# A change to a kernel

A Trainium2 kernel in raw Bass. Each change is traced through the code before it is run; then its result is given, and at the end why.

## The inputs

From the reference program:

~~~python
kernel_name = 'mk_early_fusion_d1_tok_img768_r4_f15a4a'
~~~

The reference program's inputs, by name, type and shape:

~~~text
x: float32 [64, 3, 224, 224]
txt: float32 [64, 128, 192]
L0_tok_ln_gamma: float32 [3840]
L0_tok_ln_beta: float32 [3840]
L0_tok_W: float32 [3840, 192]
L0_tok_b: float32 [192]
L0_attn_norm_scale: float32 [192]
L0_attn_norm_bias: float32 [192]
L0_attn_W_attn: float32 [192, 576]
L0_attn_b_attn: float32 [576]
L0_attn_W_proj: float32 [192, 192]
L0_attn_b_proj: float32 [192]
L0_attn_sinks: float32 [12]
L0_attn_rezero: float32 [1]
L0_ffn_slots: float32 [64, 192]
L0_ffn_scale: float32 [64]
L0_ffn_fc1_weight: float32 [64, 192, 768]
L0_ffn_fc1_bias: float32 [64, 768]
L0_ffn_fc2_weight: float32 [64, 768, 192]
L0_ffn_fc2_bias: float32 [64, 192]
L0_ffn_norm_weight: float32 [192]
~~~

## The kernel

This version passes the check below. Parts that the changes do not touch are left out, as marked.

~~~python
from contextlib import ExitStack
import concourse.bass as bass
from concourse import mybir
F32 = mybir.dt.float32
BF16 = mybir.dt.bfloat16
ACT = mybir.ActivationFunctionType
ALU = mybir.AluOpType
AX = mybir.AxisListType
B = 64
C = 3
IMG = 224
PATCH = 16
GRID = IMG // PATCH
D = 192
HALF = D // 2
TXT = 128
PATCHES = GRID * GRID
T = PATCHES + TXT
TILE = PATCHES // 2
KP = PATCH * PATCH * 5 * C
ROWS = C * (PATCH + 2)
WIN2 = 9
EPS = 1e-5
NH = 12
HD = D // NH
PAIR = HD // 2
PARTS = 3
K_PART = [0, 0, 0, 1, 1, 2]
Q_PART = [0, 1, 2, 0, 1, 0]
SLOTS = len(K_PART)
SINK_ROW = SLOTS * HD
MAX_ROW = SINK_ROW + PARTS
STACK = MAX_ROW + PARTS
KEYS = T + 1
KTILES = [(0, 128, 0), (128, 128, 127), (256, KEYS - 256, 255)]
QTILES = [(0, 68), (68, 128), (196, 128)]
TTILES = [(0, TILE), (TILE, TILE), (2 * TILE, TXT)]
GROUPS = [(TILE, 0, 2), (TXT, 2, 3)]
STRIP = 32
EMBED_AT = [0, 5, 1, 0, 2, 0, 0, 0, 1, 0, 0, 4,
            1, 1, 1, 1, 1, 0, 0, 0, 0, 0, 0, 0]
EXPC = 295
MASKED = -1e30
NS = 64
F = 768
FC = F // 128
SQ, SE = 2, 2
GROUP = 4
SC, BK4, BK5, BK6, BK7 = 0, 4, 5, 6, 7
def early_fusion_kernel(nc, x, txt, gamma, beta, W, bias, nscale, nbias, Wa, ba, Wproj, bp, sinks, rezero, slots, scale,
                        fc1, b1, fc2, b2, nw, ident_c, causal_c, cos_c, sin_c, mult_c, out):
    himg = nc.dram_tensor("residual_image", (B // GROUP, TILE, GROUP, 2, D), F32, kind="Internal").ap()
    htxt = nc.dram_tensor("residual_text", (B // GROUP, TXT, GROUP, D), F32, kind="Internal").ap()
    cscr = nc.dram_tensor("combine_weights", (B // GROUP, 2, NS, GROUP // 2, T), F32, kind="Internal").ap()
    oscr = nc.dram_tensor("expert_outputs", (B, NS, D), F32, kind="Internal").ap()
    with ExitStack() as ctx:
        def sb(name, shape, dt=F32, c=ctx):
            return c.enter_context(nc.sbuf_tensor(name, shape, dt))
        ps = ctx.enter_context(nc.psum_tensor("ps", [128, 8, 512], F32))
        ident = sb("ident", [128, 128])
        y_all = sb("y_all", [HALF + 1, 2, NS, B])
        with ExitStack() as layers:
            window_w = sb("window_w", [2 * ROWS, WIN2, D + 1], F32, layers)
# ... lines 64 to 75 left out
            with ExitStack() as work:
                def tmp(name, shape, dt=F32):
                    return work.enter_context(nc.sbuf_tensor(name, shape, dt))
                xw = tmp("xw", [2 * ROWS, GRID, IMG])
                xw_cols = xw[:].rearrange("p i (j w) -> p (i j) w", w=PATCH)[:, :, 0:WIN2]
                xp = tmp("xp", [2 * ROWS, WIN2, PATCHES])
                strips, per_strip = tmp("strips", [128, PATCHES]), tmp("per_strip", [128, 1])
                xsq = tmp("xsq", [2 * ROWS, WIN2, PATCHES])
                h_new = [tmp(f"h_new{i}", [128, 3, D]) for i in range(2)]
                h_held = tmp("h_held", [128, 3, D])
                h1 = tmp("h1", [128, 3, D])
                xhat = tmp("xhat", [128, 3, D])
                z = tmp("z", [128, 3, D])
# ... lines 89 to 119 left out
                RUN = PATCH * 5 * C
                LEAD = 5 * C
                TAPS = 11 * LEAD
                EDGE = [1, 0, 2, 1, 1]
                MOVED = [0, 0, 0, 1, 2]
# ... lines 125 to 144 left out
                class Signal:
                    def __init__(self, name, per):
                        self.sem, self.per = work.enter_context(nc.semaphore(name)), per
                    def wait(self, engine, batch, k=None, apart=False):
                        k = self.per if k is None else k
                        if isinstance(batch, int):
                            if batch < 0:
                                return
                            if batch >= B:
                                batch, k = B - 1, self.per
                        if apart:
                            engine.wait_ge(prepared, 1)
                        engine.wait_ge(self.sem, batch * self.per + k)
                x_in = Signal("x_in", 16 * 10)
                txt_in, held, c_out = (
                    Signal(n, 16) for n in ("txt_in", "held", "c_out"))
                stack_in = Signal("stack_in", 16 * 24)
                h_out = Signal("h_out", 16 * 2)
                max_in = [Signal(f"max_in{g}", 16) for g in range(2)]
                embed_mm, strips_mm, squares_mm, xt_mm, v_mm, yt_mm, proj_mm = (
                    Signal(n, 1) for n in ("embed_mm", "strips_mm", "squares_mm", "xt_mm", "v_mm", "yt_mm", "proj_mm"))
                zt_mm, l_mm, lt_mm, ct_mm, d_mm, ym_mm = (
                    Signal(n, 1) for n in ("zt_mm", "l_mm", "lt_mm", "ct_mm", "d_mm", "ym_mm"))
                s_mm, st_mm = (
                    Signal(n, NH) for n in ("s_mm", "st_mm"))
                mt_mm, qk_mm = (
                    Signal(n, 2) for n in ("mt_mm", "qk_mm"))
                pv_mm, yr_mm = (
                    Signal(n, 3) for n in ("pv_mm", "yr_mm"))
                sq_ready, strips_ready, xt_ready, v_ready, yt_ready, zt_ready, zs_ready = (
                    Signal(n, 1) for n in ("sq_ready", "strips_ready", "xt_ready", "v_ready", "yt_ready", "zt_ready", "zs_ready"))
                l_scaled, ce_ready, de_ready, ct_ready, ym_ready = (
                    Signal(n, 1) for n in ("l_scaled", "ce_ready", "de_ready", "ct_ready", "ym_ready"))
                exp_ready = Signal("exp_ready", NH)
                pv_ready = Signal("pv_ready", 3)
                p1_ready, p2_ready = (
                    Signal(n, 2) for n in ("p1_ready", "p2_ready"))
# ... lines 182 to 194 left out
                def sems(*names):
                    return (work.enter_context(nc.semaphore(n)) for n in names)
# ... lines 197 to 205 left out
                def vector_row(v):
                    return v.rearrange("(o d) -> o d", o=1)
                def load_shift(engine, n):
                    src = W.rearrange("(r q s c) d -> s c r q d", r=PATCH, s=5, c=C)[n]
                    lo, hi, dr = {3: (0, PATCH - 1, 1), 4: (1, PATCH, -1)}.get(n, (0, PATCH, 0))
                    for copy, k, q0, nq in ((0, EDGE[n], 0, WIN2 - EDGE[n]), (1, 0, WIN2 - EDGE[n], PATCH - WIN2 + EDGE[n])):
                        rows = spread[n][copy:2 * ROWS:2]
                        for c in range(C):
                            engine.dma_start(rows[C * lo + c:C * (hi - 1) + c + 1:C, k:k + nq], src[c, lo + dr:hi + dr, q0:q0 + nq]
                                             ).then_inc(w_in[n], 16)
                        if n >= 3:
                            at, r = (C * PATCH, 0) if n == 3 else (C * PATCH + C, PATCH - 1)
                            engine.dma_start(rows[at:at + C, k:k + nq], src[:, r, q0:q0 + nq]).then_inc(w_in[n], 16)
                W_PIECES = [6, 6, 6, 8, 8]
                def load_taps(engine, dst, src, signal):
                    n = TAPS - 2 * LEAD - 2
                    for copy, j, first in ((0, 2 * LEAD, 0), (1, 0, 7 * LEAD)):
                        for v, (lo, hi, dr) in enumerate(((0, PATCH, 0), (0, PATCH - 1, 1), (1, PATCH, -1))):
                            engine.dma_start(dst[copy:2 * ROWS:2][C * lo:C * hi, v, j:j + n],
                                             bass.AP(src.tensor, src.offset + RUN * (lo + dr) + first, [[RUN, hi - lo], [1, C], [1, n]])
                                             ).then_inc(signal, 16)
                        for v, at, r in ((1, C * PATCH, 0), (2, C * PATCH + C, PATCH - 1)):
                            engine.dma_start(dst[copy:2 * ROWS:2][at:at + C, v, j:j + n],
                                             bass.AP(src.tensor, src.offset + RUN * r + first, [[1, C], [1, n]])
                                             ).then_inc(signal, 16)
                TAP_PIECES = 10
                def tap(t, n, q):
                    j = LEAD * (q - EDGE[n] + 2) + C * n
                    return t[:, MOVED[n], j:j + 1]
                def run(step, engine):
                    for b in range(-3, B + 1):
                        step(b, b % 2)
                def has(batch):
                    return not isinstance(batch, int) or 0 <= batch < B
                block = work.enter_context(nc.Block())
                @block.sync
                def _(sp):
                    def one(t):
                        return t if isinstance(t, slice) else bass.ds(t, 1)
# ... lines 245 to 257 left out
                    def stack(b, i, p, side):
                        st, which = ((qst[i], Q_PART), (kst[i], K_PART))[side]
                        for slot in range(SLOTS):
                            if which[slot] == p:
                                for e in range(SE):
                                    rows = slice(SE * slot + e, SINK_ROW, SE * SLOTS)
                                    dst = st[rows] if side == 0 else st[rows, :, 1:KEYS]
                                    sp.dma_start(dst, part[p][:, side, e, :]).then_inc(stack_in.sem, 16)
                    def prepare():
                        sp.wait_ge(cleared, 1)
                        load_shift(sp, 0)
                        sp.wait_ge(pool_cleared, 1)
                        load_taps(sp, gains, gamma, gains_in)
                        for n in (1, 2):
                            sp.wait_ge(cleared, n + 1)
                            load_shift(sp, n)
                        sp.wait_ge(image_cleared, 1)
                    def place_rows():
                        sp.wait_ge(prepared, 1)
                        sp.wait_ge(pool_prepared, 1)
                        sp.wait_ge(bias_rows, 1)
                        sp.dma_start(wqk[HALF:HALF + 1, 0], brow).then_inc(placed, 16)
                        sp.dma_start(wv[HALF:HALF + 1, 0], bvrow).then_inc(placed, 16)
                        for i in range(2):
                            sp.dma_start(kst[i][SINK_ROW:MAX_ROW, :, 0:1], sink_p[:],
                                         allow_slow_non_contiguous=True).then_inc(placed, 16)
                    def step(b, i):
# ... lines 285 to 317 left out
                        if has(b):
                            h1_ready.wait(sp, b)
                            h_out.wait(sp, b - 1)
                            g, q = divmod(b, GROUP)
                            sp.dma_start(himg[g, :, q], h1[0:TILE, 0:2]).then_inc(h_out.sem, 16)
                            sp.dma_start(htxt[g, :, q], h1[:, 2]).then_inc(h_out.sem, 16)
                    prepare()
# ... lines 325 to 328 left out
                def _(pe):
                    def embed(b, n):
                        if n == 0:
                            xp_ready.wait(pe, b)
                            h1_ready.wait(pe, b - 3)
                        half, q = divmod(n, WIN2)
                        mm = pe.matmul(ps[0:TILE, BK7, half * (D + 1):(half + 1) * (D + 1)],
                                       xp[:, q, TILE * half:TILE * (half + 1)], window_w[:, q, :],
                                       start=(q == 0), stop=(q == WIN2 - 1))
                        if n == 2 * WIN2 - 1:
                            mm.then_inc(embed_mm.sem, 1)
                    def square_strips(b, columns):
                        if columns[0] == 0:
                            sq_ready.wait(pe, b)
                            v_ready.wait(pe, b - 1)
                            zt_ready.wait(pe, b - 3)
                        for q in columns:
                            s = q % 4
                            mm = pe.matmul(ps[STRIP * s:STRIP * (s + 1), BK4, 0:PATCHES],
                                           window_w[:, q, D:D + 1].broadcast_to((2 * ROWS, STRIP)),
                                           xsq[:, q, :], start=(q < 4), stop=(q + 4 >= WIN2),
                                           skip_group_check=True)
                        if q == WIN2 - 1:
                            mm.then_inc(strips_mm.sem, 1)
                    def square_sums(b):
                        strips_ready.wait(pe, b)
                        for half in range(2):
                            col = 2 * (D + 1) + half
                            mm = pe.matmul(ps[0:TILE, BK7, col:col + 1], strips[:, TILE * half:TILE * (half + 1)],
                                           per_strip[:], start=True, stop=True)
                        mm.then_inc(squares_mm.sem, 1)
                    def scores(b, i, h):
                        bank = SC + 2 * (h % 2)
                        if h == 0:
                            stack_in.wait(pe, b)
                        if h < 2:
                            rope_ready.wait(pe, b + 1, h + 1)
                        else:
                            max_ready.wait(pe, b, h - 1)
                        for q, bk, col in ((2, bank, 0), (0, bank + 1, 0), (1, bank + 1, QTILES[0][1] + 1)):
                            q0, nq = QTILES[q]
                            keys = q0 + nq + 1
                            mm = pe.matmul(ps[0:nq, bk, col:col + keys], qst[i][0:MAX_ROW, h, q0:q0 + nq],
                                           kst[i][0:MAX_ROW, h, 0:keys], start=True, stop=True)
                        mm.then_inc(s_mm.sem, 1)
                    def scores_t(b, i, h):
# ... lines 375 to 391 left out
                        pe.matmul(ps[:, bank + 1, c2:EXPC], causal[:], ident_b[:, 0:EXPC - c2], start=False,
                                  stop=True).then_inc(st_mm.sem, 1)
                    def values(b, i, g, k):
                        if k == 0:
                            exp_ready.wait(pe, b, 4 * g + 4)
                            if g == 0:
                                v_ready.wait(pe, b)
                                de_ready.wait(pe, b - 1)
                            else:
# ... lines 401 to 410 left out
                    def token_values(b, tiles):
                        for t in tiles:
                            k0, nk, _ = KTILES[t]
                            for c in range(2):
                                k = HALF + 1 - c
                                mm = pe.matmul(ps[0:nk, (BK6, BK6, BK4)[t], D * (t % 2):D * (t % 2) + D],
                                               xt[0:k, c, k0:k0 + nk], wv[0:k, c, :], start=(c == 0), stop=(c == 1))
                            if t == 2:
                                mm.then_inc(v_mm.sem, 1)
                    def turn(dst_banks, src, n_src=None):
                        for c in range(2):
                            for t, (t0, nt) in enumerate(TTILES):
                                mm = pe.transpose(ps[0:HALF, dst_banks[c], t0:t0 + nt],
                                                  src[0:nt, t, HALF * c:HALF * (c + 1)], ident[0:nt, 0:nt])
                        return mm
                    def maxima(b, g):
                        for q, (q0, nq) in enumerate(QTILES):
                            mm = pe.transpose(ps[0:PARTS * NH // 2, (BK6, BK5)[g], :].bitcast(BF16)[:, q0:q0 + nq],
                                              mpart[g][0:nq, q].rearrange("p a h -> p (a h)"), ident_b[0:nq, 0:nq])
                        mm.then_inc(mt_mm.sem, 1)
# ... lines 431 to 460 left out
                    def step(b, i):
                        moe, att, mid, front = has(b - 1), has(b), has(b + 1), has(b + 2)
                        todo = list(range(2 * WIN2)) if front else []
                        for h in range(NH):
                            if att:
                                scores(b, i, h)
                            if mid and h == 0:
                                xt_ready.wait(pe, b + 1)
                                yt_ready.wait(pe, b - 1)
                                token_values(b + 1, (0, 1))
                            if mid and h == 1:
# ... lines 472 to 475 left out
                            if moe and h == 3:
                                z_ready.wait(pe, b - 1)
                                v_ready.wait(pe, b + 1)
                                h1_ready.wait(pe, b - 1)
                                turn((BK5, BK4), z).then_inc(zt_mm.sem, 1)
                            if moe and h in (7, 8):
                                zt_ready.wait(pe, b - 1)
                                for t in (0, 1) if h == 7 else (2,):
                                    t0, nt = TTILES[t]
                                    for c in range(2):
                                        mm = pe.matmul(ps[0:nt, BK5, NS * t:NS * (t + 1)], zt[:, c, t0:t0 + nt],
                                                       slots_t[:, c, :], start=(c == 0), stop=(c == 1))
                                if h == 8:
                                    mm.then_inc(l_mm.sem, 1)
                            if front and h in (5, 6):
                                square_strips(b + 2, range(4) if h == 5 else range(4, WIN2))
                            if att and h == 8:
                                v_ready.wait(pe, b + 1, apart=True)
                                mpart_ready.wait(pe, b, 1)
                                maxima(b, 0)
                            if moe and h == 10:
                                mt_ready[0].wait(pe, b, apart=True)
                                l_scaled.wait(pe, b - 1)
                                for t, (t0, nt) in enumerate(TTILES):
                                    mm = pe.transpose(ps[0:NS, BK6, t0:t0 + nt], logit[0:nt, t, :], ident[0:nt, 0:nt])
                                mm.then_inc(lt_mm.sem, 1)
                        for h in range(NH):
# ... lines 503 to 509 left out
                            if att and h == 2:
                                l_scaled.wait(pe, b - 1, apart=True)
                                mpart_ready.wait(pe, b, 2)
                                maxima(b, 1)
                            if att and h in (5, 6, 7, 9, 10, 11):
                                values(b, i, h // 4 - 1, (h - 1) % 4)
                            if moe and h == 6:
                                zt_ready.wait(pe, b - 1, apart=True)
                                c_ready.wait(pe, b - 1)
                                for t, (t0, nt) in enumerate(TTILES):
                                    mm = pe.transpose(ps[0:NS, BK4, t0:t0 + nt], lexp[0:nt, t, :], ident[0:nt, 0:nt])
                                mm.then_inc(ct_mm.sem, 1)
                            if moe and h == 8:
                                ct_ready.wait(pe, b - 1, apart=True)
                                dn_ready.wait(pe, b - 1)
                                for t, (t0, nt) in enumerate(TTILES):
# ... lines 526 to 589 left out
                def _(act):
                    def fn(out_, in_, f, **kw):
                        return nc.scalar.activation(out_, in_, f, **kw)
                    def split(b, which, done):
                        src, dst, need = ((rot, part[0], rot_ready), (rest, part[1], rest_ready))[which]
                        for side in range(2):
                            need.wait(act, b, side + 1)
                            if side == 0:
                                stack_in.wait(act, b - 1)
                            fn(dst[:, side], src[:, side], ACT.Copy).then_inc(done.sem, 1)
                    def store_maxima(b, i, g):
                        mt_ready[g].wait(act, b)
                        st_mm.wait(act, b - 2)
                        act.dma_start(qst[i][MAX_ROW:STACK, NH // 2 * g:NH // 2 * (g + 1), :], mt[g][:]
                            ).then_inc(max_in[g].sem, 16)
                    def prepare():
# ... lines 606 to 631 left out
                        for q in range(WIN2):
                            last = fn(spread[0][:, q], spread[0][:, q], ACT.Copy, scale=tap(gains, 0, q))
                        last.then_inc(first_scaled, 1)
                        act.wait_ge(bias_added, 1)
                        for c in range(2):
                            fn(wa[:, c, :], wa[:, c, :], ACT.Copy, scale=ns[:, c:c + 1])
                        act.drain()
                        for side in range(2):
                            for e in range(2):
                                for c in range(2):
                                    src = wa[:, c, D * side:D * side + D].rearrange("p (h i e) -> p i h e", h=NH, e=2)[:, :, :, e]
                                    fn(wqk[0:HALF, c, 2 * side + e, :].rearrange("p (i h) -> p i h", h=NH), src, ACT.Copy,
                                       scale=0.25 if side == 0 else 1.0)
                        fn(wv[0:HALF], wa[:, :, 2 * D:3 * D], ACT.Copy).then_inc(qkv_scaled, 1)
                        act.wait_ge(prepared, 1)
                        act.wait_ge(pool_prepared, 1)
                    def step(b, i):
# ... lines 649 to 651 left out
                        if mid:
                            v_mm.wait(act, b + 1)
                            fn(vaug[1 - i][:, 0:2, :, 0:HD], ps[:, BK6, 0:2 * D].rearrange("p (k h d) -> p k h d", k=2, h=NH),
                               ACT.Copy)
                            nk = KTILES[2][1]
                            fn(vaug[1 - i][0:nk, 2, :, 0:HD], ps[0:nk, BK4, 0:D].rearrange("p (h d) -> p h d", h=NH),
                               ACT.Copy).then_inc(v_ready.sem, 1)
                        if moe:
                            act.drain()
                            z_ready.wait(act, b - 1)
                            beta_ready.wait(act, b - 2)
                            for t, (_, nt) in enumerate(TTILES):
                                if t > 0:
                                    act.drain()
                                last = fn(lexp[0:nt].rearrange("p t s -> p (t s)"), z[0:nt, t, :], ACT.Square,
                                          accum_out=zss[0:nt, t:t + 1])
                            last.then_inc(zs_ready.sem, 1)
                        if moe:
                            zt_mm.wait(act, b - 1)
                            fn(zt[:, 0], ps[0:HALF, BK5, 0:T], ACT.Copy)
                            fn(zt[:, 1], ps[0:HALF, BK4, 0:T], ACT.Copy).then_inc(zt_ready.sem, 1)
                        if front:
                            strips_mm.wait(act, b + 2)
                            squares_mm.wait(act, b + 1)
                            fn(strips[:], ps[:, BK4, 0:PATCHES], ACT.Copy).then_inc(strips_ready.sem, 1)
                        if mid:
                            split(b + 1, 1, p2_ready)
                        if moe:
                            l_mm.wait(act, b - 1)
                            beta_ready.wait(act, b - 1)
                            for t, (_, nt) in enumerate(TTILES):
                                last = fn(logit[0:nt, t, :], ps[0:nt, BK5, NS * t:NS * (t + 1)], ACT.Copy,
                                          scale=beta_t[0:nt, t:t + 1])
                            last.then_inc(l_scaled.sem, 1)
                        if att:
                            mt_mm.wait(act, b, 1)
# ... lines 688 to 691 left out
                        if moe:
                            lmax_ready.wait(act, b - 1)
                            for t, (_, nt) in enumerate(TTILES):
                                last = fn(lexp[0:nt, t, :], logit[0:nt, t, :], ACT.Exp, bias=lmax[0:nt, t:t + 1],
                                          accum_out=lsum[0:nt, t:t + 1])
                            last.then_inc(ce_ready.sem, 1)
                        if moe:
                            dmax_ready.wait(act, b - 1)
                            fn(dexp[:], ps[0:NS, BK6, 0:T], ACT.Exp, bias=dmax[:, 0:1],
                               accum_out=dsum[:, 0:1]).then_inc(de_ready.sem, 1)
                        for h in range(NH):
# ... lines 703 to 712 left out
                            if moe and h == 6:
                                ct_mm.wait(act, b - 1)
                                c_out.wait(act, b - 2)
                                fn(comb[:], ps[0:NS, BK4, 0:T], ACT.Copy).then_inc(ct_ready.sem, 1)
                            if att and h in (7, 11):
                                heads_out(b, h // 4 - 1)
# ... lines 719 to 723 left out
                            if front and h == 11:
                                xt_mm.wait(act, b + 2)
                                v_mm.wait(act, b + 1)
                                fn(xt[0:HALF, 0, 1:KEYS], ps[0:HALF, BK4, 0:T], ACT.Copy)
                                fn(xt[0:HALF, 1, 1:KEYS], ps[0:HALF, BK7, 0:T], ACT.Copy).then_inc(xt_ready.sem, 1)
                        if att:
                            heads_out(b, 2)
                        if has(b + 3):
                            x_in.wait(act, b + 3)
                            embed_mm.wait(act, b + 2)
                            fn(xp[:].rearrange("p w n -> p n w"), xw_cols, ACT.Copy).then_inc(xp_ready.sem, 1)
                        if att:
                            yt_mm.wait(act, b)
                            fn(yt[0:HALF, 0], ps[0:HALF, BK6, 0:T], ACT.Copy)
                            fn(yt[0:HALF, 1], ps[0:HALF, BK4, 0:T], ACT.Copy).then_inc(yt_ready.sem, 1)
                        if has(b + 3):
                            strips_mm.wait(act, b + 2)
                            act.drain()
                            if b == -3:
                                act.wait_ge(offset_mm, 1)
                                act.wait_ge(window_done, 1)
                            fn(xsq[:], xp[:], ACT.Square).then_inc(sq_ready.sem, 1)
                    def heads_out(b, g):
                        pv_mm.wait(act, b, g + 1)
                        if g == 0:
                            yr_mm.wait(act, b - 1)
                        fn(yraw[:, g, :], ps[:, BK6, 0:T], ACT.Copy).then_inc(pv_ready.sem, 1)
                    prepare()
                    run(step, act)
                @block.vector
                def _(dve):
                    def norm_stats(src, bnt, mv):
                        for t, (_, nt) in enumerate(TTILES):
                            dve.bn_stats(bnt[0:nt, t, :], src[0:nt, t, :])
                        dve.drain()
                        for t, (_, nt) in enumerate(TTILES):
                            last = dve.bn_aggr(mv[0:nt, t, :], bnt[0:nt, t, :])
                        return last
                    def prepare():
# ... lines 763 to 768 left out
                        dve.memset(kst[0][0:SINK_ROW, :, 0:1], 0.0)
                        for t in (*vaug, xt, *h_new, mv1, mv2, negmax, zss, stat1):
                            dve.memset(t[:], 0.0)
                        dve.memset(neg_half[:], -0.5)
                        dve.memset(eps[:], EPS)
                        dve.memset(zero[:], 0.0)
                        dve.memset(per_strip[:], 1.0 / STRIP)
                        for t in (lmax, lsum, mrest, rstd2):
                            dve.memset(t[:], 1.0)
                        dve.drain()
                        for i in range(2):
                            dve.memset(vaug[i][:, :, :, HD:HD + 1], 1.0)
                        dve.memset(kst[0][SINK_ROW:MAX_ROW], 0.0)
# ... lines 782 to 784 left out
                        dve.tensor_tensor_reduce(out=slsq, in0=sl, in1=sl, scale=1.0, scalar=0.0, op0=ALU.mult,
                                                 op1=ALU.add, accum_out=sn[:]).then_inc(slot_sq, 1)
                        dve.wait_ge(bias_mm, 1)
                        dve.tensor_tensor(bar[:, 0:512], ps[0:1, 2, :], bar[:, 0:512], ALU.add)
# ... lines 789 to 794 left out
                        dve.drain()
                        dve.tensor_scalar(sl, sl, sn[:, 0:1], scl[:, 0:1], ALU.mult, ALU.mult).then_inc(slot_ready, 1)
                        dve.wait_ge(first_scaled, 1)
                        dve.wait_ge(gains_in, 16 * TAP_PIECES)
                        for n in range(1, 5):
                            dve.wait_ge(w_in[n], 16 * W_PIECES[n])
                            dve.drain()
                            for q in range(WIN2):
                                added = dve.scalar_tensor_tensor(out=window_w[:, q, 0:D], in0=spread[n][:, q], scalar=tap(gains, n, q),
                                                                 in1=window_w[:, q, 0:D], op0=ALU.mult, op1=ALU.add)
                                if n == 4:
                                    added.then_inc(window_sum, 1)
                        dve.wait_ge(mult_in, 16 * 4)
                        dve.tensor_copy(window_w[:, :, D], mult_s[:])
                        dve.wait_ge(mean_mm, 1)
                        for q in range(WIN2):
                            last = dve.scalar_tensor_tensor(out=window_w[:, q, 0:D], in0=ps[0:2 * ROWS, 1, 0:D], scalar=mult_s[:, q:q + 1],
                                                            in1=window_w[:, q, 0:D], op0=ALU.mult, op1=ALU.add)
                        last.then_inc(window_done, 1)
                        dve.wait_ge(const_in, 16 * 9)
                        for side in range(2):
# ... lines 816 to 838 left out
                    def step(b, i):
                        moe, att, front = has(b - 1), has(b), has(b + 2)
                        for h in range(NH):
                            if att:
# ... lines 843 to 846 left out
                                for q, bk, col in ((2, bank, 0), (0, bank + 1, 0), (1, bank + 1, QTILES[0][1] + 1)):
                                    q0, nq = QTILES[q]
                                    keys, gone = q0 + nq + 1, KEYS - 129 - q0
                                    last = dve.tensor_tensor_reduce(
                                        out=ps[0:nq, bk, col:col + keys], in0=ps[0:nq, bk, col:col + keys],
                                        in1=late[0:nq, gone:gone + keys], scale=-1.0, scalar=-MASKED, op0=ALU.add, op1=ALU.min,
                                        accum_out=negmax[0:nq, q, h:h + 1])
                                last.then_inc(max_ready.sem, 1)
                            if moe and h == 1:
                                ln2_ready.wait(dve, b - 1)
                                ym_mm.wait(dve, b - 2)
                                zs_ready.wait(dve, b - 2)
                                for t, (_, nt) in enumerate(TTILES):
                                    last = dve.scalar_tensor_tensor(out=z[0:nt, t], in0=h1[0:nt, t], scalar=mv2[0:nt, t, 0:1],
                                                                    in1=nwb[0:nt], op0=ALU.subtract, op1=ALU.mult)
                                last.then_inc(z_ready.sem, 1)
                            if moe and h == 9:
                                l_scaled.wait(dve, b - 1)
                                for n, t0, t1 in GROUPS:
                                    last = dve.tensor_reduce(lmax[0:n, t0:t1], logit[0:n, t0:t1], AX.X, ALU.max, negate=True)
                                last.then_inc(lmax_ready.sem, 1)
                        if moe:
                            lt_mm.wait(dve, b - 1)
                            dve.tensor_reduce(dmax[:], ps[0:NS, BK6, 0:T], AX.X, ALU.max, negate=True
                                ).then_inc(dmax_ready.sem, 1)
                        if att:
                            mt_mm.wait(dve, b, 2)
                            max_in[1].wait(dve, b - 1)
                            dve.tensor_copy(mt[1][:], ps[0:PARTS * NH // 2, BK5, :].bitcast(BF16)[:, 0:T]
                                ).then_inc(mt_ready[1].sem, 1)
                        if moe:
                            ce_ready.wait(dve, b - 1)
                            dve.reciprocal(lrec[:], lsum[:])
                            dve.drain()
                            for n, t0, t1 in GROUPS:
                                last = dve.tensor_tensor(lexp[0:n, t0:t1], lexp[0:n, t0:t1], lrec[0:n, t0:t1].unsqueeze(
                                    2).broadcast_to((n, t1 - t0, NS)), ALU.mult)
                            last.then_inc(c_ready.sem, 1)
                        if moe:
                            de_ready.wait(dve, b - 1)
                            dve.reciprocal(drec[:], dsum[:])
                            dve.drain()
                            dve.tensor_scalar(dexp[:], dexp[:], drec[:, 0:1], None, ALU.mult).then_inc(dn_ready.sem, 1)
                        if front:
                            embed_mm.wait(dve, b + 2)
                            squares_mm.wait(dve, b + 2)
                            rstd1_ready.wait(dve, b + 1)
                            dve.tensor_copy(stat1[:, 0:2], ps[0:TILE, BK7, 0:2 * (D + 1)].rearrange(
# ... lines 895 to 907 left out
                        if moe:
                            d_mm.wait(dve, b - 1)
                            for n, t0, t1 in GROUPS:
                                last = dve.tensor_tensor(disp[0:n, t0:t1], ps[0:n, BK4, NS * t0:NS * t1].rearrange(
                                    "p (t s) -> p t s", s=NS), alpha[0:n, t0:t1].unsqueeze(2).broadcast_to(
                                    (n, t1 - t0, NS)), ALU.mult)
                            last.then_inc(dp_ready.sem, 1)
                        if front:
                            rstd2_ready.wait(dve, b + 2)
# ... lines 917 to 953 left out
                def _(pool):
                    def power(dst, src, e):
                        pool.drain()
                        return pool.tensor_tensor(dst, src, e, ALU.pow)
# ... lines 958 to 970 left out
                    def step(b, i):
# ... lines 972 to 977 left out
                        if moe:
# ... lines 979 to 990 left out
                            pool.drain()
                            pool.tensor_tensor(beta_t[:], pw[:], alpha[:], ALU.mult).then_inc(beta_ready.sem, 1)
                        if att:
                            maxima_parts(b, 0)
# ... lines 995 to 1002 left out
                        if front:
# ... lines 1004 to 1008 left out
                            pool.tensor_scalar(rstd1[:], rstd1[:], 0.0, EPS, ALU.max, ALU.add)
                            power(rstd1[:], rstd1[:], neg_half[0:TILE, 0:2]).then_inc(rstd1_ready.sem, 1)
                            ln1_ready.wait(pool, b + 2)
                            pool.tensor_tensor(rstd2[:], mv1[:, :, 1], eps[:], ALU.add)
# ... lines 1013 to 1018 left out
                    def prepare():
# ... lines 1020 to 1026 left out
                        pool.drain().then_inc(pool_cleared, 1)
                        pool.memset(kst[1][SINK_ROW:128], 1.0)
                        pool.memset(kst[1][0:SINK_ROW, :, KEYS:3 * 128], 0.0)
                        pool.memset(kst[1][0:SINK_ROW, :, 0:1], 0.0)
                        pool.drain()
                        pool.memset(kst[1][SINK_ROW:MAX_ROW], 0.0)
                        pool.wait_ge(slot_sq, 1)
                        pool.tensor_tensor(sn[:], sn[:], half_c[:], ALU.pow).then_inc(slot_norm, 1)
                        for i in range(2):
                            pool.memset(qst[i][SINK_ROW:128], 1.0)
                        pool.memset(yt[HALF:HALF + 1, 0], 1.0)
                        pool.memset(y_all[HALF:HALF + 1, 0], 1.0)
                        pool.drain().then_inc(pool_prepared, 1)
# ... lines 1040 to 1042 left out
        with ExitStack() as work:
            def tiles(name, shape, n):
                return [work.enter_context(nc.sbuf_tensor(f"{name}{i}", shape, F32)) for i in range(n)]
            def sems(name, n):
                return [work.enter_context(nc.semaphore(f"{name}{i}")) for i in range(n)]
            PAIRS, NPAIR, FH = 4, NS // 2, F // 2
# ... lines 1049 to 1053 left out
            b2_in, up_mm, gelu_ready, turn_mm, turned, down_mm, pair_ready = (work.enter_context(nc.semaphore(n)) for n in (
                "b2_in", "up_mm", "gelu_ready", "turn_mm", "turned", "down_mm", "pair_ready"))
            BUFS, NGROUP = 4, B // GROUP
            DUO = GROUP // 2
# ... lines 1058 to 1060 left out
            zeroed, mix_mm, summed = (work.enter_context(nc.semaphore(n)) for n in ("ow_zeroed", "mix_mm", "summed"))
# ... lines 1062 to 1065 left out
                def load_up(n):
                    p = n % PAIRS
                    for j in range(2):
                        s = 2 * n + j
                        sp.dma_start(w1[2 * p + j][0:HALF], fc1[s].rearrange("(p c) f -> p c f", c=2)).then_inc(w1_in[p], 16)
                        sp.dma_start(w1[2 * p + j][HALF:HALF + 1, 0, :].rearrange("o (a f) -> o a f", a=16),
                                     b1[s:s + 1].rearrange("o (a f) -> o a f", a=16)).then_inc(w1_in[p], 16)
                def store_pair(n):
                    sp.wait_ge(pair_ready, n + 1)
                    for j in range(2):
                        sp.dma_start(oscr[:, 2 * n + j, :], pair_out[n % PAIRS][B * j:B * (j + 1)]).then_inc(o_out[n % PAIRS], 16)
                def load_group(g):
                    k = g % BUFS
                    sp.dma_start(h_i[k][:], himg[g]).then_inc(in_sem[k], 16)
                    sp.dma_start(h_t[k][:], htxt[g]).then_inc(in_sem[k], 16)
                    for j in range(2):
                        sp.dma_start(cw[k][NS * j:NS * (j + 1)], cscr[g, j]).then_inc(in_sem[k], 16)
                def load_outputs(g):
                    k = g % BUFS
                    for j in range(2):
                        sp.dma_start(ow[k][NS * j:NS * (j + 1), :, j, :], oscr_j[j][DUO * g:DUO * (g + 1)].rearrange(
                            "k s d -> s k d")).then_inc(in_sem[k], 16)
# ... lines 1088 to 1123 left out
                def turn(n):
                    pe.wait_ge(gelu_ready, n + 1)
                    if n >= 1:
                        pe.wait_ge(turned, n)
                    for c in range(FC):
                        mm = pe.transpose(ps[:, 4 + c // 3, 128 * (c % 3):128 * (c % 3 + 1)], hidden[n % 2][:, c:F:FC], ident[:])
                    mm.then_inc(turn_mm, 1)
# ... lines 1131 to 1167 left out
                def load_down(n):
                    p = n % PAIRS
                    for j in range(2):
                        act.dma_start(w2[2 * p + j][:], fc2[2 * n + j].rearrange("(p c) d -> p c d", c=FC)).then_inc(w2_in[p], 16)
# ... lines 1172 to 1194 left out
            def _(pool):
                for k in range(BUFS):
                    pool.memset(ow[k][:], 0.0)
                pool.drain().then_inc(zeroed, 1)
            @block.vector
            def _(dve):
                def turned_copy(n):
                    dve.wait_ge(turn_mm, n + 1)
                    if n >= 2:
                        dve.wait_ge(down_mm, n - 1)
                    dve.tensor_copy(act_t[n % 2][:].rearrange("p (h c) b -> p h (c b)", h=2), ps[:, 4:6, 0:FH]
                                    ).then_inc(turned, 1)
                def take_out(n):
                    dve.wait_ge(down_mm, n + 1)
                    if n >= PAIRS:
                        dve.wait_ge(o_out[n % PAIRS], 32 * (n // PAIRS))
                    dve.tensor_copy(pair_out[n % PAIRS][:], ps[:, 6 + n % 2, 0:D]).then_inc(pair_ready, 1)
# ... lines 1212 to 1228 left out
_INS = ['x', 'txt', 'L0_tok_ln_gamma', 'L0_tok_ln_beta', 'L0_tok_W', 'L0_tok_b', 'L0_attn_norm_scale',
# ... lines 1230 to 1234 left out
    half = np.arange(PAIR, dtype=np.float32) * 2 / np.float32(HD)
# ... lines 1236 to 1239 left out
    mult = np.zeros((ROWS, 2 * WIN2), np.float32)
# ... lines 1241 to 1246 left out
    mult = np.concatenate([mult[:, :WIN2], mult[:, WIN2:]]) / np.float32(KP)
# ... lines 1248 to 1251 left out
def kernel(**inputs):
# ... lines 1253 to 1257 left out
    for name, a in [(n, inputs[n]) for n in _INS] + list(_constants().items()):
        a = _np.ascontiguousarray(a)
        arrays[f"in_{name}_dram"] = a
        args.append(nc.dram_tensor(f"in_{name}_dram", a.shape, mybir.dt.from_np(a.dtype), kind="ExternalInput").ap())
    args.append(nc.dram_tensor("out_0_dram", (B, T, D), F32, kind="ExternalOutput").ap())
# ... lines 1263 to 1266 left out
~~~

## The check

Each version is built for the chip and then run in the instruction-level simulator with its race detector on. The run must end, and the outputs must be finite and agree with the reference within bounds. A version can fail by a data race, a semaphore race, a deadlock, NaN or inf, wrong values, a read of memory that it has not written, or a refusal by the build. The simulator fills memory that was never written with NaN and refuses most reads of bytes that still belong to an earlier tile.

## Change 1, to the kernel above

~~~diff
--- before.py
+++ after.py
@@ -37,8 +37,8 @@
 TTILES = [(0, TILE), (TILE, TILE), (2 * TILE, TXT)]
 GROUPS = [(TILE, 0, 2), (TXT, 2, 3)]
 STRIP = 32
-EMBED_AT = [0, 5, 1, 0, 2, 0, 0, 0, 1, 0, 0, 4,
-            1, 1, 1, 1, 1, 0, 0, 0, 0, 0, 0, 0]
+EMBED_AT = [0, 5, 1, 1, 2, 1, 1, 1, 1, 1, 1, 3,
+            0, 0, 0, 0, 0, 0, 0, 0, 0, 0, 0, 0]
 EXPC = 295
 MASKED = -1e30
 NS = 64
@@ -79,7 +79,8 @@
                 xw = tmp("xw", [2 * ROWS, GRID, IMG])
                 xw_cols = xw[:].rearrange("p i (j w) -> p (i j) w", w=PATCH)[:, :, 0:WIN2]
                 xp = tmp("xp", [2 * ROWS, WIN2, PATCHES])
-                strips, per_strip = tmp("strips", [128, PATCHES]), tmp("per_strip", [128, 1])
+                sq_sum, ones = tmp("sq_sum", [2 * ROWS, PATCHES]), tmp("ones", [2 * ROWS, 1])
+                root, half_power = tmp("root", [2 * ROWS, WIN2]), tmp("half_power", [2 * ROWS, WIN2])
                 xsq = tmp("xsq", [2 * ROWS, WIN2, PATCHES])
                 h_new = [tmp(f"h_new{i}", [128, 3, D]) for i in range(2)]
                 h_held = tmp("h_held", [128, 3, D])
@@ -161,8 +162,8 @@
                 stack_in = Signal("stack_in", 16 * 24)
                 h_out = Signal("h_out", 16 * 2)
                 max_in = [Signal(f"max_in{g}", 16) for g in range(2)]
-                embed_mm, strips_mm, squares_mm, xt_mm, v_mm, yt_mm, proj_mm = (
-                    Signal(n, 1) for n in ("embed_mm", "strips_mm", "squares_mm", "xt_mm", "v_mm", "yt_mm", "proj_mm"))
+                embed_mm, squares_mm, xt_mm, v_mm, yt_mm, proj_mm = (
+                    Signal(n, 1) for n in ("embed_mm", "squares_mm", "xt_mm", "v_mm", "yt_mm", "proj_mm"))
                 zt_mm, l_mm, lt_mm, ct_mm, d_mm, ym_mm = (
                     Signal(n, 1) for n in ("zt_mm", "l_mm", "lt_mm", "ct_mm", "d_mm", "ym_mm"))
                 s_mm, st_mm = (
@@ -171,8 +172,8 @@
                     Signal(n, 2) for n in ("mt_mm", "qk_mm"))
                 pv_mm, yr_mm = (
                     Signal(n, 3) for n in ("pv_mm", "yr_mm"))
-                sq_ready, strips_ready, xt_ready, v_ready, yt_ready, zt_ready, zs_ready = (
-                    Signal(n, 1) for n in ("sq_ready", "strips_ready", "xt_ready", "v_ready", "yt_ready", "zt_ready", "zs_ready"))
+                sq_ready, sq_summed, xt_ready, v_ready, yt_ready, zt_ready, zs_ready = (
+                    Signal(n, 1) for n in ("sq_ready", "sq_summed", "xt_ready", "v_ready", "yt_ready", "zt_ready", "zs_ready"))
                 l_scaled, ce_ready, de_ready, ct_ready, ym_ready = (
                     Signal(n, 1) for n in ("l_scaled", "ce_ready", "de_ready", "ct_ready", "ym_ready"))
                 exp_ready = Signal("exp_ready", NH)
@@ -337,25 +338,12 @@
                                        start=(q == 0), stop=(q == WIN2 - 1))
                         if n == 2 * WIN2 - 1:
                             mm.then_inc(embed_mm.sem, 1)
-                    def square_strips(b, columns):
-                        if columns[0] == 0:
-                            sq_ready.wait(pe, b)
-                            v_ready.wait(pe, b - 1)
-                            zt_ready.wait(pe, b - 3)
-                        for q in columns:
-                            s = q % 4
-                            mm = pe.matmul(ps[STRIP * s:STRIP * (s + 1), BK4, 0:PATCHES],
-                                           window_w[:, q, D:D + 1].broadcast_to((2 * ROWS, STRIP)),
-                                           xsq[:, q, :], start=(q < 4), stop=(q + 4 >= WIN2),
-                                           skip_group_check=True)
-                        if q == WIN2 - 1:
-                            mm.then_inc(strips_mm.sem, 1)
                     def square_sums(b):
-                        strips_ready.wait(pe, b)
+                        sq_summed.wait(pe, b)
                         for half in range(2):
                             col = 2 * (D + 1) + half
-                            mm = pe.matmul(ps[0:TILE, BK7, col:col + 1], strips[:, TILE * half:TILE * (half + 1)],
-                                           per_strip[:], start=True, stop=True)
+                            mm = pe.matmul(ps[0:TILE, BK7, col:col + 1], sq_sum[:, TILE * half:TILE * (half + 1)],
+                                           ones[:], start=True, stop=True)
                         mm.then_inc(squares_mm.sem, 1)
                     def scores(b, i, h):
                         bank = SC + 2 * (h % 2)
@@ -487,8 +475,6 @@
                                                        slots_t[:, c, :], start=(c == 0), stop=(c == 1))
                                 if h == 8:
                                     mm.then_inc(l_mm.sem, 1)
-                            if front and h in (5, 6):
-                                square_strips(b + 2, range(4) if h == 5 else range(4, WIN2))
                             if att and h == 8:
                                 v_ready.wait(pe, b + 1, apart=True)
                                 mpart_ready.wait(pe, b, 1)
@@ -670,10 +656,6 @@
                             zt_mm.wait(act, b - 1)
                             fn(zt[:, 0], ps[0:HALF, BK5, 0:T], ACT.Copy)
                             fn(zt[:, 1], ps[0:HALF, BK4, 0:T], ACT.Copy).then_inc(zt_ready.sem, 1)
-                        if front:
-                            strips_mm.wait(act, b + 2)
-                            squares_mm.wait(act, b + 1)
-                            fn(strips[:], ps[:, BK4, 0:PATCHES], ACT.Copy).then_inc(strips_ready.sem, 1)
                         if mid:
                             split(b + 1, 1, p2_ready)
                         if moe:
@@ -737,12 +719,14 @@
                             fn(yt[0:HALF, 0], ps[0:HALF, BK6, 0:T], ACT.Copy)
                             fn(yt[0:HALF, 1], ps[0:HALF, BK4, 0:T], ACT.Copy).then_inc(yt_ready.sem, 1)
                         if has(b + 3):
-                            strips_mm.wait(act, b + 2)
+                            sq_summed.wait(act, b + 2)
                             act.drain()
                             if b == -3:
                                 act.wait_ge(offset_mm, 1)
                                 act.wait_ge(window_done, 1)
-                            fn(xsq[:], xp[:], ACT.Square).then_inc(sq_ready.sem, 1)
+                            for q0, q1 in ((0, 1), (1, 2), (2, 7), (7, 8), (8, 9)):
+                                last = fn(xsq[:, q0:q1], xp[:, q0:q1], ACT.Square, scale=root[:, q0:q0 + 1])
+                            last.then_inc(sq_ready.sem, 1)
                     def heads_out(b, g):
                         pv_mm.wait(act, b, g + 1)
                         if g == 0:
@@ -772,7 +756,7 @@
                         dve.memset(neg_half[:], -0.5)
                         dve.memset(eps[:], EPS)
                         dve.memset(zero[:], 0.0)
-                        dve.memset(per_strip[:], 1.0 / STRIP)
+                        dve.memset(ones[:], 1.0)
                         for t in (lmax, lsum, mrest, rstd2):
                             dve.memset(t[:], 1.0)
                         dve.drain()
@@ -869,6 +853,11 @@
                             lt_mm.wait(dve, b - 1)
                             dve.tensor_reduce(dmax[:], ps[0:NS, BK6, 0:T], AX.X, ALU.max, negate=True
                                 ).then_inc(dmax_ready.sem, 1)
+                        if front:
+                            sq_ready.wait(dve, b + 2)
+                            squares_mm.wait(dve, b + 1)
+                            dve.tensor_reduce(sq_sum[:], xsq[:].rearrange("p q n -> p n q"), AX.X, ALU.add
+                                ).then_inc(sq_summed.sem, 1)
                         if att:
                             mt_mm.wait(dve, b, 2)
                             max_in[1].wait(dve, b - 1)
@@ -1030,6 +1019,15 @@
                         pool.memset(kst[1][0:SINK_ROW, :, 0:1], 0.0)
                         pool.drain()
                         pool.memset(kst[1][SINK_ROW:MAX_ROW], 0.0)
+                        pool.drain()
+                        pool.memset(half_power[:], -0.5)
+                        pool.wait_ge(mult_in, 16 * 4)
+                        pool.tensor_scalar(root[:], mult_s[:], 1e-30, 0.0, ALU.max, ALU.add)
+                        pool.drain()
+                        pool.tensor_tensor(root[:], root[:], half_power[:], ALU.pow)
+                        pool.drain()
+                        pool.tensor_tensor(root[:], root[:], mult_s[:], ALU.mult)
+                        pool.drain()
                         pool.wait_ge(slot_sq, 1)
                         pool.tensor_tensor(sn[:], sn[:], half_c[:], ALU.pow).then_inc(slot_norm, 1)
                         for i in range(2):
~~~

### Trace

1. The hunks, in order.
 - `EMBED_AT`: new spread of the embed matmuls (PE, bank BK7).
 - Tiles: `strips` and `per_strip` go; `sq_sum`, `ones`, `root`, `half_power` come, on 108 partitions.
 - Semaphores: `strips_mm` goes and `strips_ready` becomes `sq_summed`.
 - PE: `square_strips` goes with its waits and its writes of BK4; `square_sums` reads `sq_sum` and `ones`.
 - ACT: the BK4 to `strips` copy goes; the `xsq` write becomes five scaled squares gated on `sq_summed`.
 - DVE: memset of `ones`; a new reduce of `xsq` into `sq_sum`.
 - Pool prepare: builds `root` from `mult_s`.

2. `EMBED_AT`. The old first row sums to 13 and the second to 5, in all 18 = 2 * WIN2. The new first row is 0+5+1+1+2+1+1+1+1+1+1+3 = 18 and the second is 0. The embed still opens at index 1 with 5 matmuls. BK7 was formerly held open from index 1 to index 16; it now closes by index 11, inside the old interval, so no earlier BK7 user is met. The consuming loop is left out. Could `square_sums` clear the has_written bits of BK7 in the middle of an embed group? It writes columns 386 and 387 with `start=True`. Its call is unseen, but it used to follow the strips of h 5 and 6 through ACT. An embed that ends sooner does not open that overlap.

3. Arithmetic. Formerly each of the 32 rows of a strip held the sum of mult * x², and 1/32 undid the copies. Now `root` = max(mult, 1e-30)^-0.5 * mult = sqrt(mult), and Square with that scale gives mult * x². For mult = 0, 1e15 * 0 = 0, which is finite. The 108 rows of `sq_sum` meet 108 rows of `ones`, so the contraction gives the same sum.

4. Is one scale for q = 2..6 right? `EDGE = [1, 0, 2, 1, 1]` puts shift 0 on window columns 1..16, shift 1 on 0..15, shift 2 on 2..17, and shifts 3 and 4 on 1..16. So columns 2..15 carry one count per row. Copy 0 holds columns 0..8: q = 0 and q = 1 differ and 2..8 agree. Copy 1 holds 9..17: q = 0..6 agree, and 7 (column 16) and 8 (column 17) differ. The cut (0,1),(1,2),(2,7),(7,8),(8,9) is constant within each piece for both copies. The vertical edge rows have 0, 1..1, 0 and fit too. `_constants` is partly left out, but its shape agrees with this geometry.

5. `root` before its first read. Pool waits `mult_in` at 64, as DVE does in `dve.wait_ge(mult_in, 16 * 4)`. Each dependent Pool instruction has a `pool.drain()` before it, including one between the memset of `half_power` and the pow. All come before `pool.drain().then_inc(pool_prepared, 1)`, and ACT ends prepare with `act.wait_ge(pool_prepared, 1)`, so ACT's reads follow. All operands are in SBUF, and ALU.pow on Pool is already used for `sn`. Could the new wait form a cycle? The issuer of the mult DMAs is left out. Pool has already given `pool_cleared` by then, and no printed gate makes a DMA issuer wait on `slot_norm`. Nothing printed closes a cycle.

6. `xsq` hand-offs. At b = -3 ACT waits `sq_summed` for batch -1, which returns, then writes batch 0 and raises `sq_ready` to 1. DVE at b = -2 waits `sq_ready` >= 1, and `squares_mm` of -1 returns; it reduces and raises `sq_summed` to 1. ACT at the end of b = -2 waits `sq_summed` >= 1 and overwrites `xsq` with batch 1. Middle, b = 10: DVE waits `sq_ready` >= 13 and `squares_mm` >= 12. Last, b = 61: `sq_ready` >= 64; at b = 62 neither side works. The five squares are disjoint and ACT is strict FIFO, so the increment on the last covers them. `act.drain()` still separates the `xp` copy from the squares.

7. `sq_sum` and `ones`. PE waits `sq_summed` before reading; DVE waits `squares_mm` of the previous batch before rewriting. The memset of `ones` has a `dve.drain()` after it and precedes every `sq_summed`. The reduce takes [108, 196, 9] over its last axis into [108, 196], a legal SBUF to SBUF operation.

8. Deadlock inside a step. The reduce stands after `lt_mm`, which PE gives at h = 10 of its first loop, and before `mt_mm` part 2, given at h = 2 of the second. The old strips ended at h = 6, so `square_sums(b + 2)` lies later than that. A placement in the second loop finds DVE free: its twelve maxima need only first-loop scores and ACT's `l_scaled`. `sq_ready(b + 2)` comes from ACT's step b - 1, whose last waits are met by PE's step b - 1. No cycle shows.

9. Removed waits. On PE `v_ready` (b + 1), `zt_ready` (b - 1) and `sq_ready` go; on ACT, `strips_mm` and `squares_mm` (b + 1). Who else orders BK4? With moe, h = 3 waits `v_ready.wait(pe, b + 1)`, and h = 7 waits `zt_ready.wait(pe, b - 1)` before the combine transposes. With att, h = 8 waits `v_ready` of b + 1. At b = 63 and 64 there were no strips in the old code either.

10. One step remains: b = -1, with mid and front but neither att nor moe. `token_values(0, ...)` writes BK4, ACT reads it and raises `v_ready`, and later the turn for `xt` of batch 1 writes BK4, which ACT reads after `xt_mm`. Formerly `square_strips` waited on `v_ready`, and `square_sums` waited on ACT's strips copy. Now `square_sums(1)` waits on DVE, which rests on `sq_ready(1)` from ACT's step -2, before that read. So in step -1 no printed PE wait orders the turn behind ACT's read. The turn's own waits are among the lines left out; a `v_ready` wait there would settle it. It is an open point, not a finding.

11. Space: 788 bytes per partition go and 784 + 4 + 36 + 36 = 860 come, growth of 72. No printed line still uses a removed name.

12. Weighing. Values, new operands and the new hand-offs all close on printed lines. The riskiest new access is ACT's read of `root`, closed by `act.wait_ge(pool_prepared, 1)`. The remaining risk is the BK4 order at b = -1, which would be a data race if the hidden turn relied on the strips. No printed line shows a failure, so a pass is forecast, with a data race as the first alternative.

Verdict before the run: it passes the check (chance of passing: 72 in 100).

### Result

The version passed the check. It also gave the right result on a Trainium2 chip.

## Why change 1 passed

A near version failed with a data race:

~~~text
RaceCondition: Serialization hazard (Pool instruction with Q7 core 6 writing SBUF partitions 96-111 then Pool instruction with Q7 core 0 writing SBUF partitions 96-111): the earlier instruction is Pool instruction #19 and engine Pool is only synchronized with Pool instructions through #18 when the current instruction issues; two Q7 cores both reading, or both writing, the same 16 SBUF partitions at the same time can corrupt data and hang the Pool engine (seen on trn2 hardware). Make the Pool engine wait for the earlier instruction's completion before it issues the current one.
Earlier instruction:
[cut]
~~~

From that version to this one:

~~~diff
--- before.py
+++ after.py
@@ -1028,4 +1028,5 @@
                         pool.drain()
                         pool.tensor_tensor(root[:], root[:], mult_s[:], ALU.mult)
+                        pool.drain()
                         pool.wait_ge(slot_sq, 1)
                         pool.tensor_tensor(sn[:], sn[:], half_c[:], ALU.pow).then_inc(slot_norm, 1)
~~~

The weak place is the Pool engine's start-up sequence. `root` has `2 * ROWS` = 108 partitions and starts at 0, so in `pool.tensor_tensor(root[:], root[:], mult_s[:], ALU.mult)` core 6 writes from partition 96 up. `SINK_ROW` is 6 * 16 = 96, so `pool.memset(qst[i][SINK_ROW:128], 1.0)` starts at 96, and there core 0 takes partitions 96-111.

The two write different tiles, so no data dependency shows the hazard. The message states the rule that decides it: two Q7 cores both writing the same 16 partitions at once can corrupt data and hang the engine. The Trainium skill's GPSIMD page adds that consecutive Pool instructions are not a barrier between cores.

The near version lacked only the `pool.drain()` after that multiply. Its message has core 6 as instruction #19 and then core 0, both on 96-111, with Pool synchronized only through #18. The pair is likely the multiply and the first `qst` memset. `pool.wait_ge(slot_sq, 1)` waits for DVE, not for Pool's own write.

The added drain completes the multiply first. The hunk's opening `pool.drain()` does the same the other way round, between `pool.memset(kst[1][SINK_ROW:MAX_ROW], 0.0)`, which starts at 96, and the 108-partition `half_power` memset; removing that one is not run.

The trace in hindsight. The forecast was right, but its reasons miss the nearest danger. Step 5 decided it for `root`: it checks drains only between "dependent" Pool instructions. It never asks which core serves partitions 96-111 when the next operand starts at 96, and does not mention the drain after the multiply.

Step 8 is false in "its twelve maxima need only first-loop scores and ACT's `l_scaled`": that DVE loop also waits `ln2_ready`, `ym_mm` and `zs_ready` at h = 1, and some of its lines are left out. It is also wrong that the last waits of ACT's step b - 1 are met by PE: the last printed one there, `sq_summed` of b + 1, is met by DVE's step b - 1. Step 8's order for `square_sums`, step 2's embed order and step 4's values of `mult` also rested on left-out lines.

Step 10's doubt about BK4 at b = -1 is settled for the simulator by the race-free run. The hidden wait that orders it is not shown.

To carry over. When Pool instructions are inserted among others, compare the start partitions of neighbouring operands, unrelated tiles included: where one starts at 0 and reaches past 96 and a later one starts at 96, check that a Pool drain or completion wait stands between them.
